# A change to a kernel

A Trainium2 kernel in raw Bass. Each change is traced through the code before it is run; then its result is given, and at the end why.

## The inputs

From the reference program:

~~~python
kernel_name = 'mk_decoder_preln_d4_seqx_r8_5da453'
~~~

The reference program's inputs, by name, type and shape:

~~~text
x: float32 [32, 128, 128]
ctx_1024: float32 [32, 128, 128]
mask_BxS2_ik0: int32 [32, 128]
mask_BxSxS2_fk0: float32 [32, 128, 128]
L0_attn_in_proj_w: float32 [800, 128]
L0_attn_conv_w: float32 [512, 4]
L0_attn_conv_b: float32 [512]
L0_attn_dt_bias: float32 [32]
L0_attn_A_log: float32 [32]
L0_attn_D_skip: float32 [32]
L0_attn_norm_w: float32 [256]
L0_attn_out_proj_w: float32 [128, 256]
L0_attn_ln_w: float32 [128]
L0_attn_ln_b: float32 [128]
L0_xattn_Wq1: float32 [128, 512]
L0_xattn_Wk1: float32 [128, 512]
L0_xattn_Wv1: float32 [128, 512]
L0_xattn_Wk2: float32 [128, 512]
L0_xattn_Wv2: float32 [128, 512]
L0_xattn_Wo: float32 [512, 128]
L0_xattn_bo: float32 [128]
L0_ffn_gate_w: float32 [16, 128]
L0_ffn_gate_bias: float32 [16]
L0_ffn_Wg: float32 [16, 64, 128]
L0_ffn_Wu: float32 [16, 64, 128]
L0_ffn_Wd: float32 [16, 128, 64]
L0_ffn_Ws_g: float32 [128, 128]
L0_ffn_Ws_u: float32 [128, 128]
L0_ffn_Ws_d: float32 [128, 128]
L1_attn_Wc_down: float32 [128, 64]
L1_attn_Wq_up: float32 [64, 128]
L1_attn_Wkv_up: float32 [64, 16]
L1_attn_Wc_proj: float32 [128, 128]
L1_xattn_Wq: float32 [128, 128]
L1_xattn_bq: float32 [128]
L1_xattn_Wk: float32 [128, 128]
L1_xattn_bk: float32 [128]
L1_xattn_Wv: float32 [128, 128]
L1_xattn_bv: float32 [128]
L1_xattn_Wo: float32 [128, 128]
L1_xattn_bo: float32 [128]
L1_ffn_rw1: float32 [128, 128]
L1_ffn_rb1: float32 [128]
L1_ffn_rw2: float32 [128, 8]
L1_ffn_rb2: float32 [8]
L1_ffn_ew1: float32 [8, 128, 256]
L1_ffn_eb1: float32 [8, 256]
L1_ffn_ew2: float32 [8, 256, 128]
L1_ffn_eb2: float32 [8, 128]
L2_attn_wq: float32 [128, 128]
L2_attn_bq: float32 [128]
L2_attn_wk: float32 [128, 128]
L2_attn_bk: float32 [128]
L2_attn_wv: float32 [128, 128]
L2_attn_bv: float32 [128]
L2_xattn_wq: float32 [128, 128]
L2_xattn_wk: float32 [128, 128]
L2_xattn_wv: float32 [128, 128]
L2_xattn_fc_w: float32 [128, 128]
L2_xattn_fc_b: float32 [128]
L2_xattn_rel_table: float32 [511, 16]
L2_ffn_Wr: float32 [128, 8]
L2_ffn_Wu: float32 [7, 128, 512]
L2_ffn_Wg: float32 [7, 128, 512]
L2_ffn_Wd: float32 [7, 512, 128]
L2_ffn_Wu_s: float32 [128, 512]
L2_ffn_Wg_s: float32 [128, 512]
L2_ffn_Wd_s: float32 [512, 128]
L3_attn_key_param: float32 [1, 32, 128]
L3_attn_Wq: float32 [128, 128]
L3_attn_bq: float32 [128]
L3_attn_Wk: float32 [128, 128]
L3_attn_bk: float32 [128]
L3_attn_Wv: float32 [128, 128]
L3_attn_bv: float32 [128]
L3_attn_Wo: float32 [128, 128]
L3_attn_bo: float32 [128]
L3_xattn_Wout: float32 [128, 128]
L3_xattn_bout: float32 [128]
L3_ffn_weight_q: int8 [128, 128]
L3_ffn_weight_scale: float32 [128]
L3_ffn_bias: float32 [128]
~~~

## The kernel

This version passes the check below. Parts that the changes do not touch are left out, as marked.

~~~python
import concourse.bass as bass
import concourse.mybir as mybir
import numpy as np
from contextlib import ExitStack
F32 = mybir.dt.float32
BF16 = mybir.dt.bfloat16
ALU = mybir.AluOpType
ACT = mybir.ActivationFunctionType
AX = mybir.AxisListType
NB = 32
T = 128
D = 128
GROUP = 4
NG = NB // GROUP
BANK = 512
# ... lines 16 to 26 left out
    def sbuf(self, name, shape, dtype=F32):
        return self.ctx.enter_context(self.nc.sbuf_tensor(f"{self.name}_{name}", shape, dtype, side=self.side))
# ... lines 29 to 48 left out
        per, order.n = order.n, 0
# ... lines 50 to 54 left out
def pipelined(eng, order, start, body, per=None):
    start()
    before = order.n if order is not None else 0
# ... lines 58 to 60 left out
        per = base - before if per is None else per
# ... lines 62 to 70 left out
def bcast(ap, shape, axis):
    return ap.unsqueeze(axis).broadcast_to(shape)
def layernorm_stats(nc, dve, order, x, i, stats, moments, pad, count=GROUP):
    for u in range(count):
        last = nc.vector.bn_stats(stats[:, u, :], x[:, i * count + u, :])
# ... lines 76 to 78 left out
        last = nc.vector.bn_aggr(moments[:, u, :], stats[:, u, :])
# ... lines 80 to 86 left out
        last = nc.vector.tensor_scalar(h[:, u, :], x[:, i * count + u, :], moments[:, u, 0:1], rstd[:, u:u + 1],
                                       ALU.subtract, ALU.mult)
    return last
HEADS = 16
HD = D // HEADS
HALF = HEADS // 2
UNITS = 2 * GROUP
QUAD = 32
OWN = 4 * (4 * QUAD + HD)
def attention16_biased(nc, name, x, const, w, at, ctx_t):
    scale = float(HD) ** -0.5
    UNITS16 = 2 * NB
    with ExitStack() as ctx:
        L = Layer(nc, ctx, name, at.side)
# ... lines 101 to 106 left out
        q_t = L.sbuf("q_t", [D, 2, GROUP * T])
# ... lines 108 to 111 left out
        spread = L.sbuf("spread", [D, 4, 4, T])
        bias = L.sbuf("bias", [T, HEADS, T])
# ... lines 114 to 134 left out
        scored = L.sem("scored")
# ... lines 136 to 138 left out
        turned = L.sem("turned")
# ... lines 140 to 148 left out
        TURN_H, QUERIES, KEYS, VALUES, PROJECT = 1, 2, 3, 4, 6
        with nc.Block() as block:
# ... lines 151 to 159 left out
            def _(pe):
# ... lines 161 to 167 left out
                        last = nc.tensor.transpose(p_misc[:, u * T:(u + 1) * T], h[:, u, :], const["ident"][:, :])
# ... lines 169 to 172 left out
                def keys(j):
# ... lines 174 to 188 left out
                def scores(g):
# ... lines 190 to 194 left out
                    for k in range(2):
                        strip = slice(QUAD * (2 * half + k), QUAD * (2 * half + k + 1))
                        last = nc.tensor.matmul(p_score[g % 2][:, k, :, :], q_t[strip, j % 2, u * T:(u + 1) * T],
                                                spread[strip, s % 4, :, :], start=True, stop=True)
                    last.then_inc(scored, 1)
                def transposes(g):
                    pe.wait_ge(expd, g + 1)
                    for bank in range(2):
                        if g >= 1:
                            pe.wait_ge(turned_out, 2 * g + bank - 1)
                        for k in range(4):
                            last = nc.tensor.transpose(p_trans[:, bank, k, :], probs[:, g % 4, 4 * bank + k, :],
                                                       const["ident"][:, :])
                        last.then_inc(turned, 1)
# ... lines 209 to 266 left out
            def _(act):
                act.wait_ge(at.loaded, at.count)
                def copy_h(j):
                    act.wait_ge(trans, j + 1)
                    nc.scalar.copy(h_t[:, :], p_misc[:, :]).then_inc(h_t_ready, 1)
                def copy_queries(j):
                    act.wait_ge(proj, j * 3 + 1)
                    nc.scalar.activation(q_t[:, j % 2, :], p_misc[:, :], ACT.Copy, scale=scale).then_inc(q_ready, 1)
                def copy_keys(j):
                    act.wait_ge(proj, j * 3 + 2)
                    nc.scalar.copy(k_t[:, j % 2, :], p_misc[:, :]).then_inc(k_ready, 1)
                def exponent(g):
                    act.wait_ge(topped, g + 1)
                    for k in range(HALF):
                        last = nc.scalar.activation(probs[:, g % 4, k, :], probs[:, g % 4, k, :], ACT.Exp,
                                                    bias=minus_top[:, g % 4, k:k + 1])
                    last.then_inc(expd, 1)
                def copy_turned(g):
                    if g >= 4:
                        act.wait_ge(weighed, g // 2 - 1)
                    for bank in range(2):
                        act.wait_ge(turned, 2 * g + bank + 1)
# ... lines 289 to 307 left out
            def _(dve):
# ... lines 309 to 323 left out
                def add_bias(g):
                    half = g % 2
                    dve.wait_ge(scored, g + 1)
                    if g >= 4:
                        dve.wait_ge(turned, 2 * (g - 3))
# ... lines 329 to 383 left out
            def _(pool):
                def norm_scale(j):
                    layernorm_rstd(nc, pool, stats_ready, j, const["minus_half"], moments, rstd).then_inc(rstd_ready, 1)
                def spread_keys(s):
                    j, u = divmod(s, GROUP)
                    pool.wait_ge(k_ready, j + 1)
                    if s >= 4:
                        pool.wait_ge(scored, 2 * s - 6)
# ... lines 392 to 401 left out
def attention16_turned(nc, name, x, const, w, at, ctx_t=None, latent=False, causal=False, key_mask=False,
                       qkv_bias=False, out_bias=False):
    scale = float(HD) ** -0.5
    with ExitStack() as ctx:
        L = Layer(nc, ctx, name, at.side)
# ... lines 407 to 413 left out
        q_t = L.sbuf("q_t", [D, 2, GROUP * T])
# ... lines 415 to 428 left out
        scaled_bq = L.sbuf("scaled_bq", [D, 1])
# ... lines 430 to 456 left out
        scored = L.sem("scored")
# ... lines 458 to 476 left out
        TURN_H, LATENT, QUERIES, KEYS, VALUES, PROJECT = 1, 2, 3, 4, 5, 7
        with nc.Block() as block:
# ... lines 479 to 488 left out
            def _(pe):
# ... lines 490 to 497 left out
                        last = nc.tensor.transpose(p_misc[:, u * T:(u + 1) * T], h[:, u, :], const["ident"][:, :])
# ... lines 499 to 505 left out
                def keys(j):
# ... lines 507 to 526 left out
                def scores(b):
# ... lines 528 to 533 left out
                    for i in range(4):
                        out, row = score_buffer(b, i // 2)[:, i % 2, :, :], slice(QUAD * i, QUAD * i + 1)
# ... lines 536 to 540 left out
                    for i in range(4):
                        nc.tensor.matmul(score_buffer(b, i // 2)[:, i % 2, :, :], q_t[strip_of(i), q, tokens(b)],
                                         spread_k[strip_of(i), b % 2, :, :], start=not masks, stop=True).then_inc(scored, 1)
                def turn_top(b):
                    pe.wait_ge(reduced, 2 * b + 2)
                    nc.tensor.transpose(score_buffer(b, 1)[:, 0, 0, :], top[:, b % 2, :, :].rearrange("p h d -> p (h d)"),
                                        const["ident"][:, :]).then_inc(top_turned, 1)
                def turned_scores(b):
                    q = b // GROUP % 2
                    pe.wait_ge(spread_q_ready, b + 1)
                    pe.wait_ge(spread_top_ready, b + 1)
                    if b >= 1:
                        pe.wait_ge(expd, 2 * b)
                    if b + 1 < NB:
                        pe.wait_ge(reduced, 2 * b + 3)
                    if causal:
                        for i in range(4):
                            nc.tensor.matmul(turned_buffer(b, i // 2)[:, i % 2, :, :], causal_b[:, :],
                                             bcast(ident_b[:, :], [T, 4, T], 1), start=True, stop=False)
                    for i in range(4):
                        nc.tensor.matmul(turned_buffer(b, i // 2)[:, i % 2, :, :], k_t[strip_of(i), q, tokens(b)],
                                         spread_q[strip_of(i), b % 2, :, :], start=not causal, stop=False)
                    for i in range(4):
                        nc.tensor.matmul(turned_buffer(b, i // 2)[:, i % 2, :, :], minus[strip_of(i), :],
                                         spread_top[strip_of(i), b % 2, :, :], start=False, stop=True).then_inc(shifted, 1)
# ... lines 566 to 616 left out
            def _(act):
                act.wait_ge(at.loaded, at.count)
                act.wait_ge(setup, 1)
                def copy_prepared(j, step):
                    if j >= NG:
                        return
                    if step == TURN_H:
                        act.wait_ge(trans, j + 1)
                        nc.scalar.copy(h_t[:, :], p_misc[:, :]).then_inc(h_t_ready, 1)
                    if step == LATENT and latent:
                        act.wait_ge(lat_done, j + 1)
                        nc.scalar.copy(lat_t[:, :], p_misc[0:64, :]).then_inc(lat_ready, 1)
                    if step == QUERIES:
# ... lines 630 to 633 left out
                        else:
                            nc.scalar.activation(q_t[:, j % 2, :], p_misc[:, :], ACT.Copy, scale=scale).then_inc(q_ready, 1)
                    if step == KEYS:
                        act.wait_ge(proj, j * 3 + 2)
                        if qkv_bias:
                            nc.scalar.activation(k_t[:, j % 2, :], p_misc[:, :], ACT.Identity, bias=w["bk"][:, 0:1]).then_inc(k_ready, 1)
                        else:
                            nc.scalar.copy(k_t[:, j % 2, :], p_misc[:, :]).then_inc(k_ready, 1)
                def exponentials(b):
                    if b >= 2:
                        act.wait_ge(weighed, b - 1)
                    for half in range(2):
                        act.wait_ge(shifted, 4 * b + 2 * half + 2)
                        bias = {"bias": mask_col[:, b:b + 1]} if key_mask else {}
# ... lines 648 to 661 left out
            def _(dve):
# ... lines 663 to 689 left out
                def reduce(b):
                    for half in range(2):
                        dve.wait_ge(scored, 4 * b + 2 * half + 2)
# ... lines 693 to 719 left out
                    nc.vector.tensor_copy(ident_b[:, :], const["ident"][:, :])
# ... lines 721 to 758 left out
            def _(pool):
                def norm_scale(j):
                    layernorm_rstd(nc, pool, stats_ready, j, const["minus_half"], moments, rstd).then_inc(rstd_ready, 1)
                def spread(b):
                    q = b // GROUP % 2
                    pool.wait_ge(k_ready, b // GROUP + 1)
                    if b >= 2:
                        pool.wait_ge(scored, 4 * b - 4)
# ... lines 767 to 788 left out
def attention8(nc, name, x, const, w, at, ctx_t):
    HEADS8, HD8, KEYS, BLOCKS = 8, 64, 2 * T, 4
    PER = 3 * BLOCKS
    with ExitStack() as ctx:
        L = Layer(nc, ctx, name, at.side)
# ... lines 794 to 800 left out
        q_t = L.sbuf("q_t", [T, 2, BLOCKS, GROUP * T])
        keys = L.sbuf("keys", [T, 2, BLOCKS, GROUP, KEYS])
# ... lines 803 to 819 left out
        scored = L.sem("scored")
# ... lines 821 to 859 left out
        with nc.Block() as block:
# ... lines 861 to 869 left out
            def _(pe):
# ... lines 871 to 880 left out
                        last = nc.tensor.transpose(out[:, u * T:(u + 1) * T], h[:, u, :], const["ident"][:, :])
# ... lines 882 to 896 left out
                def scores(g):
# ... lines 898 to 902 left out
                    for b in (2 * half, 2 * half + 1):
                        for odd in range(2):
                            rows = slice(HD8 * odd, HD8 * (odd + 1))
# ... lines 906 to 908 left out
                    last.then_inc(scored, 1)
                def transposes(g):
                    pe.wait_ge(scaled, g + 1)
                    for pair in range(2):
                        out = ring("probs", g, pair)
                        for k in range(4):
                            last = nc.tensor.transpose(out[:, k * T:(k + 1) * T],
                                                       probs[:, g % 2, 2 * pair + k // 2, (k % 2) * T:(k % 2 + 1) * T],
                                                       const["ident"][:, :])
                        last.then_inc(filled, 1)
# ... lines 919 to 974 left out
            def _(act):
# ... lines 976 to 980 left out
                def copy_h(j):
                    nc.scalar.copy(h_t[:, j % 2, :], ring("h", j)[:, :]).then_inc(evicted, 1)
# ... lines 983 to 1010 left out
                def copy_output(s):
                    if s >= 1:
                        act.wait_ge(added, s)
                    nc.scalar.copy(update[:, :], ring("out", s)[:, 0:D]).then_inc(evicted, 1)
# ... lines 1015 to 1044 left out
            def _(dve):
# ... lines 1046 to 1053 left out
                def find_top(g):
                    dve.wait_ge(scored, g + 1)
# ... lines 1056 to 1058 left out
                    nc.vector.tensor_reduce(minus_top[:, g % 2, :], s, AX.X, ALU.max, negate=True).then_inc(topped, 1)
# ... lines 1060 to 1114 left out
def experts(nc, name, x, const, w, at, kind):
    gated = kind == "groups"
    n_exp = 16 if gated else 8
    per = 1 if gated else 2
# ... lines 1119 to 1121 left out
    PAIRS, ROWS = NG // 2, 2 * GROUP
# ... lines 1123 to 1126 left out
    with ExitStack() as ctx:
        L = Layer(nc, ctx, name, at.side)
# ... lines 1129 to 1159 left out
        p_out = L.psum("p_out", [T, BANK])
# ... lines 1161 to 1176 left out
        spread = L.sem("spread")
# ... lines 1178 to 1195 left out
        with nc.Block() as block:
# ... lines 1197 to 1200 left out
            def _(pe):
# ... lines 1202 to 1208 left out
                        last = nc.tensor.transpose(p_misc[:, u * T:(u + 1) * T], h[:, g % 2, u, :], const["ident"][:, :])
# ... lines 1210 to 1216 left out
                def route_logits(j):
# ... lines 1218 to 1220 left out
                    for n in range(2):
                        source = h_t[:, (2 * j + n) % 4, :] if gated else r1[:, n, :]
                        for u in range(GROUP):
                            row = n * GROUP + u
# ... lines 1225 to 1227 left out
                def turn_weights(g):
# ... lines 1229 to 1233 left out
                    for u in range(GROUP):
                        row = g % 2 * GROUP + u
# ... lines 1236 to 1244 left out
                def gate_step(k):
# ... lines 1246 to 1256 left out
                    if e < n_weights and s % per == 0:
# ... lines 1258 to 1263 left out
                        nc.tensor.matmul(p_spread[n % 2][:, :], pick[:, e, :], parts[:, g % 4, :], start=True, stop=True)\
                            .then_inc(spread, 1)
# ... lines 1266 to 1320 left out
            def _(act):
                act.wait_ge(at.loaded, at.count)
                def copy_h(g):
                    act.wait_ge(trans, g + 1)
                    nc.scalar.copy(h_t[:, g % 4, :], p_misc[:, :]).then_inc(h_t_ready, 1)
                def route_first(g):
                    act.wait_ge(r1_done, g + 1)
                    nc.scalar.activation(r1[:, g % 2, :], p_misc[:, :], ACT.Silu, bias=w["rb1"][:, 0:1]).then_inc(r1_ready, 1)
# ... lines 1329 to 1336 left out
                def copy_parts(g):
# ... lines 1338 to 1340 left out
                    nc.scalar.copy(parts[:, g % 4, :], p_misc[:, :]).then_inc(parts_ready, 1)
                def copy_out(g):
# ... lines 1343 to 1345 left out
                    nc.scalar.copy(out_t[:, :], p_out[:, :]).then_inc(out_t_ready, 1)
# ... lines 1347 to 1354 left out
                for k in range(NS):
# ... lines 1356 to 1359 left out
                    bias = {} if gated else {"bias": w["eb1"][:, k % steps:k % steps + 1]}
                    nc.scalar.activation(act_out[:, k % 4, :], p_gate[k % 2][:, :], ACT.Silu, **bias).then_inc(acted, 1)
# ... lines 1362 to 1380 left out
            def _(dve):
# ... lines 1382 to 1500 left out
                for k in range(NS):
# ... lines 1502 to 1516 left out
                    if e < n_weights:
                        n = g * n_weights + e
                        dve.wait_ge(spread, n + 1)
# ... lines 1520 to 1551 left out
def experts_routed(nc, name, x, const, w, at):
# ... lines 1553 to 1555 left out
    TILES = (NB * T + ROUTED * (T - 1)) // T
    ROWS = TILES * T + NB * T
    NONE = TILES * T
    HB = NB // 2
# ... lines 1560 to 1562 left out
    with ExitStack() as ctx:
        L = Layer(nc, ctx, name, at.side)
# ... lines 1565 to 1582 left out
        earlier = L.sbuf("earlier", [T, NB, NE])
# ... lines 1584 to 1645 left out
        with nc.Block() as block:
# ... lines 1647 to 1666 left out
            def _(pe):
# ... lines 1668 to 1674 left out
                        last = nc.tensor.transpose(p_turn[j % 2][:, u * T:(u + 1) * T], h[:, j * GROUP + u, :], const["ident"][:, :])
# ... lines 1676 to 1712 left out
                        last = nc.tensor.transpose(p_turn[1][:, u * T:(u + 1) * T], out_t[:, u * T:(u + 1) * T], const["ident"][:, :])
# ... lines 1714 to 1732 left out
                def turn_tile(t):
# ... lines 1734 to 1738 left out
                    nc.tensor.transpose(p_turn[0][:, 0:T], tile_h[:, t % LOADS, :], const["ident"][:, :]).then_inc(tile_turned, 1)
# ... lines 1740 to 1780 left out
            def _(act):
                act.wait_ge(at.loaded, at.count)
                def copy_h(j):
                    act.wait_ge(trans, j + 1)
                    nc.scalar.copy(h_t[:, j, :], p_turn[j % 2][:, :]).then_inc(h_t_ready, 1)
# ... lines 1786 to 1789 left out
                def copy_out(j):
# ... lines 1791 to 1793 left out
                    nc.scalar.copy(out_t[:, :], p_turn[0][:, :]).then_inc(out_t_ready, 1)
                def copy_tile(t):
# ... lines 1796 to 1798 left out
                    nc.scalar.copy(tile_t[:, t % 2, :], p_turn[0][:, 0:T]).then_inc(tile_t_ready, 1)
                def copy_hidden(t):
# ... lines 1801 to 1803 left out
                    nc.scalar.copy(hidden_t[:, t % 2, :], p_turn[1][:, :]).then_inc(hidden_t_ready, 1)
# ... lines 1805 to 1835 left out
            def _(dve):
# ... lines 1837 to 1839 left out
                nc.vector.tensor_copy(before_b[:, :], w["before"][:, :])
# ... lines 1841 to 1852 left out
                def route_shift(half):
                    rows = slice(half * HB, (half + 1) * HB)
# ... lines 1855 to 1859 left out
                def route_pick(half):
                    rows = slice(half * HB, (half + 1) * HB)
# ... lines 1862 to 1864 left out
                    nc.vector.tensor_copy(hot_b[:, rows, :], hot[:, rows, :]).then_inc(hot_ready, 1)
# ... lines 1866 to 1980 left out
def attention1(nc, name, x, const, w, at, aps, cross):
    scale = 1.0 / 32.0 if cross else float(D) ** -0.5
    with ExitStack() as ctx:
        L = Layer(nc, ctx, name, at.side)
# ... lines 1985 to 1991 left out
        q_t = L.sbuf("q_t", [D, GROUP * T])
# ... lines 1993 to 2008 left out
        p_out = L.psum("p_out", [T, GROUP, D])
# ... lines 2010 to 2021 left out
        scored = L.sem("scored")
# ... lines 2023 to 2025 left out
        turned = L.sem("turned")
# ... lines 2027 to 2036 left out
        with nc.Block() as block:
            @block.sync
            def _(sp):
                def load_group(j, q):
                    group, columns = bass.ts(j, GROUP), bass.ts(j, GROUP * T)
                    if not isinstance(j, int) or j >= 2:
                        sp.wait_ge(scored, j - 1)
# ... lines 2044 to 2061 left out
            def _(pe):
# ... lines 2063 to 2066 left out
                        last = nc.tensor.transpose(p_misc[:, u * T:(u + 1) * T], h[:, u, :], const["ident"][:, :])
# ... lines 2068 to 2078 left out
                def scores(i, p):
# ... lines 2080 to 2085 left out
                    queries, keys = (h_t, k_t[:, p, :]) if cross else (q_t, k_t[:, 0, :])
# ... lines 2087 to 2089 left out
                    last.then_inc(scored, 1)
                def transposes(j, q):
                    if cross:
                        pe.wait_ge(masked, j + 1)
                    else:
                        pe.wait_ge(expd, j + 1)
                    for u in range(GROUP):
                        last = nc.tensor.transpose(p_trans[:, u * T:(u + 1) * T], probs[:, q, u, :], const["ident"][:, :])
                    last.then_inc(turned, 1)
# ... lines 2099 to 2114 left out
                        last = nc.tensor.transpose(p_q[:, u * T:(u + 1) * T], att[:, u, :], const["ident"][:, :])
# ... lines 2116 to 2142 left out
            def _(act):
                act.wait_ge(at.loaded, at.count)
                def copy_h(j):
                    act.wait_ge(trans, j + 1)
                    nc.scalar.copy(h_t[:, :], p_misc[:, :]).then_inc(h_t_ready, 1)
                def project(j):
# ... lines 2149 to 2151 left out
                    nc.scalar.activation(q_t[:, :], p_q[:, :], ACT.Identity, bias=w["bq"][:, 0:1]).then_inc(q_ready, 1)
                    act.wait_ge(proj, 3 * j + 2)
                    nc.scalar.activation(k_t[:, 0, :], p_k[:, :], ACT.Identity, bias=w["bk"][:, 0:1]).then_inc(k_ready, 1)
                def exponent(i, p):
                    act.wait_ge(shifted, i + 1)
                    nc.scalar.activation(probs[:, p, :, :], probs[:, p, :, :], ACT.Exp, scale=scale).then_inc(expd, 1)
                def copy_turned(j):
                    act.wait_ge(turned, j + 1)
                    nc.scalar.copy(probs_t[:, :], p_trans[:, :]).then_inc(turned_out, 1)
                def copy_att(j):
                    if cross:
                        act.wait_ge(att_turned, j + 1)
                        nc.scalar.copy(att_t[:, :], p_q[:, :]).then_inc(att_t_ready, 1)
# ... lines 2165 to 2181 left out
            def _(dve):
# ... lines 2183 to 2197 left out
                def shift(i, p):
                    dve.wait_ge(scored, i + 1)
# ... lines 2200 to 2202 left out
                def sums(i, p):
                    dve.wait_ge(expd, i + 1)
                    order.then(nc.vector.tensor_reduce(total[:, p, :], probs[:, p, :, :], AX.X, ALU.add))
# ... lines 2206 to 2210 left out
                def divide(j, q):
                    dve.wait_ge(weighed, j + 1)
                    dve.wait_ge(added, j + 1)
                    nc.vector.tensor_tensor(att[:, :, :], p_out[:, :, :], bcast(total[:, q, :], [T, GROUP, D], 2),
# ... lines 2215 to 2250 left out
def state_space(nc, name, x, const, w, at):
    NH, P8, NC = 32, 8, 4
    QH = 8
    QUAD = 32
# ... lines 2255 to 2257 left out
    TAPS = 4
    TILE = 64
    with ExitStack() as ctx:
        L = Layer(nc, ctx, name, at.side)
# ... lines 2262 to 2345 left out
        def group_at(g, step):
            i, off = divmod(g - step, NU)
            return i if off == 0 and 0 <= i < NG else None
# ... lines 2349 to 2352 left out
        with nc.Block() as block:
# ... lines 2354 to 2357 left out
            def _(pe):
# ... lines 2359 to 2363 left out
                def turn_h(k):
                    pe.wait_ge(normed, k + 1)
                    out = ring(slot_of(TURNED, k))
                    for u in range(GROUP):
                        last = nc.tensor.transpose(out[:, 0, u * T:(u + 1) * T], h[:, u, :], const["ident"][:, :])
# ... lines 2369 to 2407 left out
                def turn_x(k, b):
# ... lines 2409 to 2412 left out
                    for u in range(GROUP):
                        last = nc.tensor.transpose((p_b, p_a)[b][:, u * T:(u + 1) * T], conv[:, k % 2, b, u, :],
                                                   const["ident"][:, :])
                    last.then_inc(x_turned, 1)
                def segments(g):
# ... lines 2418 to 2424 left out
                    tile = lambda odd: slice(odd * TILE, (odd + 1) * TILE)
# ... lines 2426 to 2492 left out
            def _(act):
                act.wait_ge(at.w_first, 16 * FIRST_LOADS)
                nc.scalar.activation(neg_a[:, :], w["a_log"][:, :], ACT.Exp).then_inc(rates, 1)
                def copy_h(k):
                    slot = slot_of(TURNED, k)
                    act.wait_ge(filled, slot + 1)
                    nc.scalar.copy(h_t[:, :], p_ring[slot % 2][:, 0, :]).then_inc(evicted, 1)
                def norm_apply(k):
# ... lines 2501 to 2504 left out
                    for u in range(GROUP):
                        last = nc.scalar.activation(h[:, u, :], x[:, k * GROUP + u, :], ACT.Identity, bias=offset[:, u:u + 1],
                                                    scale=rstd[:, u:u + 1])
                    last.then_inc(normed, 1)
                def apply_output(i):
                    act.wait_ge(o_offset_ready, i + 1)
                    for u in range(GROUP):
                        last = nc.scalar.activation(o[:, u, :], o[:, u, :], ACT.Identity, bias=o_offset[:, u:u + 1],
                                                    scale=o_rstd[:, u:u + 1])
                    last.then_inc(o_ready, 1)
                def pad_block(k, c):
# ... lines 2516 to 2520 left out
                    nc.scalar.copy(padded[:, c, :, TAPS - 1:], source)
                    nc.scalar.activation(conv[:, k % 2, c, :, :], source, ACT.Identity, bias=w["conv_b"][:, c:c + 1],
                                         scale=w["conv_w"][:, c, TAPS - 1:TAPS]).then_inc(evicted, 1)
                def time_exp(k):
                    act.wait_ge(dt_in, k + 1)
                    nc.scalar.activation(dt_raw[:, :, :], dt_raw[:, :, :], ACT.Exp, scale=-1.0).then_inc(dt_exp, 1)
                def split_high(k):
                    act.wait_ge(cum_done, k + 1)
                    nc.scalar.copy(high[:, :], p_a[:, :]).then_inc(high_ready, 1)
# ... lines 2530 to 2570 left out
            def _(dve):
# ... lines 2572 to 2574 left out
                def constants():
# ... lines 2576 to 2582 left out
                    for b in range(2):
                        nc.vector.tensor_scalar(skip[:, b, :], const["ident"][:, :], w["d_skip"][:, b:b + 1], None, ALU.mult)
# ... lines 2585 to 2774 left out
def sparse_cross_quantized(nc, name, x, const, w, at, aps):
    S = 32
    ROWS = GROUP * HEADS
    LI = 16
    MAGIC = 12582912.0
    scale = float(HD) ** -0.5
    cross_scale = 1.0 / 32.0
    with ExitStack() as ctx:
        L = Layer(nc, ctx, name, at.side)
        stats = [L.sbuf(f"stats{n}", [T, GROUP, 6]) for n in range(3)]
        moments = [L.sbuf(f"moments{n}", [T, GROUP, 2]) for n in range(3)]
        pad = [L.sbuf(f"pad{n}", [T, 1]) for n in range(3)]
# ... lines 2787 to 2805 stand in the diff
        y_t = L.sbuf("y_t", [D, GROUP * T])
        ctx_k = L.sbuf("ctx_k", [D, 2, GROUP * T])
        ctx_v = L.sbuf("ctx_v", [T, 2, GROUP, D])
        drop = L.sbuf("drop", [T, 2, GROUP, T])
        probs = L.sbuf("probs", [T, GROUP, T])
# ... lines 2811 to 2823 left out
        p_hq = L.psum("p_hq", [T, BANK])
        p_out = L.psum("p_out", [T, GROUP, D])
        p_s = [L.psum(f"p_s{n}", [T, BANK]) for n in range(4)]
# ... lines 2827 to 2836 left out
        scored = L.sem("scored")
        z_ready = L.sem("z_ready")
        tau_ready = L.sem("tau_ready")
        tau_turned = L.sem("tau_turned")
        tau_t_ready = L.sem("tau_t_ready")
        turned = L.sem("turned")
# ... lines 2843 to 2880 left out
        SORTED = len(STEPS)
        SCAN, INVERSE, TAU = SORTED, SORTED + 1, SORTED + 2
        PERIOD = TAU + 1
        BEFORE, BEHIND, IN_CROSS, IN_QUANT = -12, TAU + 1, TAU + 13, TAU + 25
        FIRST, END = BEFORE, (NG - 1) * PERIOD + IN_QUANT + 10
        def group_at(g, step):
# ... lines 2887 to 2893 stand in the diff
                return blocks[:, :, 0:p], blocks[:, :, p:2 * p]
            inner = blocks[:, :, k:2 * p - k].rearrange("p b (m e) -> p b m e", e=2 * k)
            return inner[:, :, :, 0:k], inner[:, :, :, k:2 * k]
        def ends(t, p, k):
            return bass.AP(t.tensor, t.offset, [t.ap[0], [2 * p, ROWS * S // (2 * p)], [2 * p - k, 2], [1, k]])
# ... lines 2899 to 2901 left out
        with nc.Block() as block:
# ... lines 2903 to 2924 left out
            def _(pe):
                pe.wait_ge(at.loaded, at.count)
                nc.tensor.matmul(p_hq[:, 0:S], w["wk"][:, :], w["key_t"][:, :], start=True, stop=True)\
                    .then_inc(kv_done, 1)
                pe.wait_ge(kv_ready, 2)
                nc.tensor.matmul(p_hq[:, 0:D], k_rep[:, :, :], w["wv"][:, :], start=True, stop=True).then_inc(kv_done, 1)
                pe.wait_ge(kv_ready, 3)
                def turn_h(k):
                    pe.wait_ge(normed[SPARSE], k + 1)
                    for u in range(GROUP):
                        last = nc.tensor.transpose(p_hq[:, u * T:(u + 1) * T], h[SPARSE][:, u, :], const["ident"][:, :])
                    last.then_inc(h_turned[SPARSE], 1)
# ... lines 2937 to 2961 stand in the diff
                def project(k):
                    pe.wait_ge(o_of_ready, 4 * (k + 1))
                    for li in range(LI):
                        for hb in range(4):
                            rows = slice(32 * hb, 32 * hb + 32)
                            made = nc.tensor.matmul(p_s[hb][:, 0:T], w["wo"][rows, li, :], o_of[rows, :, li, :],
                                                    start=(li == 0), stop=(li == LI - 1))
                            if li == LI - 1:
                                made.then_inc(projected, 1)
                def turn_out(k):
                    pe.wait_ge(y_t_ready, 4 * (k + 1))
                    for u in range(GROUP):
                        last = nc.tensor.transpose(p_out[:, u, :], y_t[:, u * T:(u + 1) * T], const["ident"][:, :])
                    last.then_inc(out_done, 1)
                def cross_turn_h(k):
# ... lines 2977 to 2979 left out
                    for u in range(GROUP):
                        last = nc.tensor.transpose(p_cross[:, u * T:(u + 1) * T], h[CROSS][:, u, :], const["ident"][:, :])
# ... lines 2982 to 2989 left out
                def cross_transposes(k):
                    pe.wait_ge(cross_masked, k + 1)
                    for u in range(GROUP):
                        last = nc.tensor.transpose(p_cross[:, u * T:(u + 1) * T], probs[:, u, :], const["ident"][:, :])
# ... lines 2994 to 3001 left out
                def turn_att(k):
                    pe.wait_ge(cross_divided, k + 1)
                    for u in range(GROUP):
                        last = nc.tensor.transpose(p_cross[:, u * T:(u + 1) * T], att[:, u, :], const["ident"][:, :])
# ... lines 3006 to 3013 left out
                def turn_quant(k):
# ... lines 3015 to 3017 left out
                    for u in range(GROUP):
                        last = nc.tensor.transpose(p_quant[:, u * T:(u + 1) * T], q[:, u, :], const["ident"][:, :])
# ... lines 3020 to 3023 left out
                    pe.wait_ge(q8_t_ready, k + 1)
                    for u in range(GROUP):
                        last = nc.tensor.matmul(p_quant[:, u * D:(u + 1) * D], q8_t[:, u * T:(u + 1) * T], wq8[:, :],
                                                start=True, stop=True)
                    last.then_inc(quant_out, 1)
# ... lines 3029 to 3037 stand in the diff
                        project(k)
                    if (k := group_at(g, BEHIND + 10)) is not None:
                        turn_out(k)
                    if (k := group_at(g, BEFORE + 3)) is not None:
                        turn_h(k)
# ... lines 3043 to 3063 left out
            def _(act):
                act.wait_ge(kv_ready, 3)
                def norm_apply(layer, k):
                    act.wait_ge(offset_ready[layer], k + 1)
                    if k >= 1:
                        act.wait_ge(rounded if layer == QUANT else h_turned[layer], k)
                    for u in range(GROUP):
                        last = nc.scalar.activation(h[layer][:, u, :], x[:, k * GROUP + u, :], ACT.Identity,
                                                    bias=offset[layer][:, u:u + 1], scale=rstd[layer][:, u:u + 1])
# ... lines 3073 to 3079 stand in the diff
                def copy_weighed(k, b):
                    act.wait_ge(weighed, 4 * k + b + 1)
                    nc.scalar.copy(o_of[:, b, :, :].rearrange("p l t -> p t l"),
                                   p_s[b][:, :].rearrange("p (t l) -> p t l", l=LI)).then_inc(o_of_ready, 1)
                def copy_projected(k, hb):
                    act.wait_ge(projected, 4 * k + hb + 1)
                    nc.scalar.activation(
                        y_t[:, :].rearrange("p (u b q o) -> p b u q o", u=GROUP, b=4, q=4)[:, :, :, hb, :],
                        p_s[hb][:, 0:T].rearrange("p (b u o) -> p b u o", b=4, u=GROUP),
                        ACT.Identity, bias=w["bo"][:, 0:1]).then_inc(y_t_ready, 1)
                def copy_h(k):
                    act.wait_ge(h_turned[SPARSE], k + 1)
# ... lines 3092 to 3102 stand in the diff
                    src, dst = step_buffers(k, n)
                    act.wait_ge(stepped, len(KEEPS) * k + m + 1)
                    if m >= 1:
                        act.wait_ge(kept, len(KEEPS) * k + m)
                    nc.scalar.copy(ends(dst, half, gap), ends(src, half, gap)).then_inc(kept, 1)
                def cross_copy_h(k):
                    act.wait_ge(h_turned[CROSS], k + 1)
                    nc.scalar.copy(h_t[CROSS][:, :], p_cross[:, :]).then_inc(h_t_ready[CROSS], 1)
                def exponent(k):
# ... lines 3112 to 3114 left out
                    for u in range(GROUP):
                        last = nc.scalar.activation(probs[:, u, :], p_cross[:, u * T:(u + 1) * T], ACT.Exp, bias=minus_top[:, u:u + 1],
                                                    scale=cross_scale, accum_out=total[:, u:u + 1])
                    last.then_inc(cross_expd, 1)
                def cross_copy_turned(k):
                    act.wait_ge(cross_turned, k + 1)
                    nc.scalar.copy(probs_t[:, :], p_cross[:, :]).then_inc(cross_turned_out, 1)
                def divide(k):
# ... lines 3123 to 3126 left out
                    for u in range(GROUP):
                        last = nc.scalar.activation(att[:, u, :], p_cross[:, u * D:(u + 1) * D], ACT.Copy, scale=total[:, u:u + 1])
                    last.then_inc(cross_divided, 1)
                def copy_att(k):
                    act.wait_ge(att_turned, k + 1)
                    nc.scalar.copy(att_t[:, :], p_cross[:, :]).then_inc(att_t_ready, 1)
# ... lines 3133 to 3135 left out
                def copy_quant(k):
                    act.wait_ge(q_turned, k + 1)
                    nc.scalar.copy(q8_t[:, :], p_quant[:, :]).then_inc(q8_t_ready, 1)
                def scale_output(k):
# ... lines 3140 to 3142 left out
                    for u in range(GROUP):
                        last = nc.scalar.activation(out8[:, u, :], p_quant[:, u * D:(u + 1) * D], ACT.Copy, scale=scale8[:, u:u + 1])
                    last.then_inc(quant_scaled, 1)
                for g in range(FIRST, END):
                    for n in KEEPS:
                        if (k := group_at(g, n)) is not None:
                            keep_ends(k, n)
# ... lines 3150 to 3156 stand in the diff
                        if (k := group_at(g, BEHIND + 9 + b // 2)) is not None:
                            copy_projected(k, b)
                    if (k := group_at(g, BEFORE + 3)) is not None:
                        norm_apply(SPARSE, k)
                    if (k := group_at(g, BEFORE + 4)) is not None:
# ... lines 3162 to 3188 left out
            def _(dve):
# ... lines 3190 to 3196 left out
                def constants():
                    dve.wait_ge(at.loaded, at.count)
                    nc.vector.tensor_scalar(scaled_bq[:, :], w["bq"][:, :], scale, None, ALU.mult)
# ... lines 3200 to 3203 left out
                    dve.wait_ge(kv_done, 1)
                    order.then(nc.vector.tensor_scalar(k_t[:, :], p_hq[:, 0:S], w["bk"][:, 0:1], None, ALU.add))
                    nc.vector.tensor_copy(k_rep[:, :, :], bcast(k_t[:, :], [D, 4, S], 1)).then_inc(kv_ready, 1)
                    nc.vector.tensor_tensor(keys[:, :, :], bcast(k_t[:, :], [D, HEADS, S], 1),
                                            bcast(const["head_of"][:, :], [D, HEADS, S], 2), ALU.mult)
# ... lines 3209 to 3215 stand in the diff
                            vals_of[rows, :, 32 * hb:32 * hb + HD],
                            vals[rows, :].rearrange("p (b q e) -> p b q e", b=4, e=HD)[:, :, hb, :])
                    last.then_inc(kv_ready, 1)
                def sort(k, n):
                    if n == 0:
                        dve.wait_ge(z_ready, GROUP * (k + 1))
# ... lines 3222 to 3234 left out
                sums, ranked = step_buffers(0, SORTED - 1)
                def scan(k):
                    dve.wait_ge(kept, len(KEEPS) * (k + 1))
                    order.then(nc.vector.tensor_tensor_scan(flat(sums), flat(starts[:, :, :]), flat(ranked), 0.0, ALU.mult, ALU.add))
                def inverse():
# ... lines 3240 to 3246 stand in the diff
                    order.then(nc.vector.tensor_tensor(rows_of(k), rows_of(k), p_out[:, :, :], ALU.add))
                def cross_top(k):
                    dve.wait_ge(cross_scored, k + 1)
                    order.then(nc.vector.tensor_reduce(minus_top[:, :], by_token(p_cross[:, :]), AX.X, ALU.max, negate=True))
                    nc.vector.tensor_scalar(minus_top[:, :], minus_top[:, :], cross_scale, None, ALU.mult).then_inc(cross_topped, 1)
# ... lines 3252 to 3261 left out
                def largest(k):
                    dve.wait_ge(mag_ready, k + 1)
                    order.then(nc.vector.tensor_reduce(amax[:, :], mag[:, :, :], AX.X, ALU.max))
# ... lines 3265 to 3280 left out
                for g in range(FIRST, END):
# ... lines 3282 to 3290 left out
                    if (k := group_at(g, BEHIND + 11)) is not None:
# ... lines 3292 to 3353 left out
TABLE = [
    (0, "ident", "ident", 0, False),
# ... lines 3356 to 3450 left out
def lay_out(a):
# ... lines 3452 to 3454 left out
    o["ident"] = np.eye(T, dtype=np.float32)
# ... lines 3456 to 3458 left out
    o["head_of"] = c(np.repeat(np.eye(HEADS, dtype=np.float32), HD, axis=0))
# ... lines 3460 to 3464 left out
    o["l1_wk"] = np.tile(a["L1_attn_Wkv_up"][:, :HD], (1, HEADS))
    o["l1_wv"] = np.tile(a["L1_attn_Wkv_up"][:, HD:], (1, HEADS))
# ... lines 3467 to 3479 left out
    rows = lambda e: c((of_parts * np.pad(e, ((0, 32 - e.shape[0]), (0, 0), (0, 0)))[None]).reshape(T, *e.shape[1:]))
    o["pick8"] = rows(np.repeat(np.eye(8, dtype=np.float32)[:, :, None], T, axis=2))
    o["before"] = np.triu(np.ones((T, T), np.float32), 1)
    o["tile_no"] = np.arange(38, dtype=np.float32).reshape(1, 38)
    o["l0f_pick"] = rows(np.repeat(np.eye(16, dtype=np.float32), 64, axis=1).reshape(16, 8, T))
# ... lines 3485 to 3487 left out
        both = np.concatenate([a[f"L0_ffn_W{n}"].reshape(8, T, D), a[f"L0_ffn_{s}"][None]])
        o[f"l0f_w{n}"] = c(both.transpose(2, 0, 1))
    both = np.concatenate([a["L0_ffn_Wd"].transpose(0, 2, 1).reshape(8, T, D), a["L0_ffn_Ws_d"].T[None]])
# ... lines 3491 to 3498 left out
        both = np.concatenate([a[f"L2_ffn_W{n}"], a[f"L2_ffn_W{n}_s"][None]])
        o[f"l2f_w{n}"] = c(both.transpose(1, 0, 2).reshape(D, 32, T))
    both = np.concatenate([a["L2_ffn_Wd"], a["L2_ffn_Wd_s"][None]])
# ... lines 3502 to 3545 left out
CONST = ("ident", "minus_half", "head_of", "slot_of", "falling4", "falling8", "falling16")
def claim(nc, aps, ctx, layer, side, const):
    tiles, jobs = {}, []
    for of, key, name, parts, wide in TABLE:
# ... lines 3550 to 3561 left out
        jobs.append((t[tuple(slice(None) for _ in t.shape)], src))
    if layer == 7:
        tiles["rel"] = ctx.enter_context(nc.sbuf_tensor("w7_rel", [T, HEADS, T], F32, side=side))
        for head in range(HEADS):
            jobs.append((tiles["rel"][:, head, :], bass.AP(aps["rel_table"].tensor, head * 511 + 128, [[1, T], [1, T]])))
    return tiles, jobs
def build(nc, aps):
    with ExitStack() as ctx:
        x = ctx.enter_context(nc.sbuf_tensor("x_res", [T, NB, D], F32, side="left"))
        const = {}
# ... lines 3572 to 3580 left out
        def store(sp, i):
            if i is None:
                sp.wait_ge(done, 16 * NG)
            else:
                group = slice(i * GROUP, (i + 1) * GROUP)
# ... lines 3586 to 3588 left out
        tiles, jobs = {}, {}
        tiles[0], jobs[0] = claim(nc, aps, held[0], 0, sides[0], const)
# ... lines 3591 to 3606 left out
def kernel(**inputs):
# ... lines 3608 to 3610 left out
    used = {row[2] for row in TABLE} | {"x", "ctx_t", "ctx", "drop", "rel_table"}
# ... lines 3612 to 3614 left out
        array = np.ascontiguousarray(arrays[name])
# ... lines 3616 to 3621 left out
~~~

## The check

Each version is built for the chip and then run in the instruction-level simulator with its race detector on. The run must end, and the outputs must be finite and agree with the reference within bounds. A version can fail by a data race, a semaphore race, a deadlock, NaN or inf, wrong values, a read of memory that it has not written, or a refusal by the build. The simulator fills memory that was never written with NaN and refuses most reads of bytes that still belong to an earlier tile.

## Change 1, to the kernel above

~~~diff
--- before.py
+++ after.py
@@ -2787,19 +2787,19 @@
         rstd = [L.sbuf(f"rstd{n}", [T, GROUP]) for n in range(3)]
         h = [L.sbuf(f"h{n}", [T, GROUP, D]) for n in range(3)]
         h_t = [L.sbuf(f"h_t{n}", [D, GROUP * T]) for n in range(2)]
-        q_t = L.sbuf("q_t", [D, GROUP * T])
+        q_t = L.sbuf("q_t", [D, 2, GROUP * T])
         scaled_bq = L.sbuf("scaled_bq", [D, 1])
         k_t = L.sbuf("k_t", [D, S])
         k_rep = L.sbuf("k_rep", [D, 4, S])
         keys = L.sbuf("keys", [D, HEADS, S])
         vals = L.sbuf("vals", [T, D])
         vals_of = L.sbuf("vals_of", [T, 4, T])
-        z = L.sbuf("z", [T, 2, ROWS, S])
+        z = L.sbuf("z", [T, ROWS, S])
         srt = [L.sbuf(f"srt{n}", [T, ROWS, S]) for n in range(2)]
         starts = L.sbuf("starts", [T, ROWS, S])
-        minus_tau = L.sbuf("minus_tau", [T, 2, ROWS])
-        tau_t = L.sbuf("tau_t", [HEADS, GROUP * T])
-        spread = L.sbuf("spread", [HEADS, HEADS, S])
+        minus_tau = L.sbuf("minus_tau", [T, GROUP, 4, S])
+        tau_t = L.sbuf("tau_t", [T, GROUP * T])
+        spread = L.sbuf("spread", [T, 4, S])
         offset = [L.sbuf(f"offset{n}", [T, GROUP]) for n in range(3)]
         a_t = L.sbuf("a_t", [T, 4, GROUP * T])
         o_of = L.sbuf("o_of", [T, 4, LI, S])
@@ -2887,7 +2887,7 @@
             k, off = divmod(g - step, PERIOD)
             return k if off == 0 and 0 <= k < NG else None
         def step_buffers(k, n):
-            return (srt[(n - 1) % 2][:, :, :] if n else z[:, k % 2, :, :]), srt[n % 2][:, :, :]
+            return (srt[(n - 1) % 2][:, :, :] if n else z[:, :, :]), srt[n % 2][:, :, :]
         def pairs(t, p, k):
             blocks = t.rearrange("p r s -> p (r s)").rearrange("p (b e) -> p b e", e=2 * p)
             if k == p:
@@ -2937,25 +2937,26 @@
                 def queries(k):
                     pe.wait_ge(h_t_ready[SPARSE], k + 1)
                     nc.tensor.matmul(p_hq[:, :], w["wq"][:, :], h_t[SPARSE][:, :], start=True, stop=True).then_inc(proj, 1)
+                strip = lambda b: slice(32 * b, 32 * b + 32)
                 def scores(k):
                     pe.wait_ge(q_ready, k + 1)
                     for u in range(GROUP):
-                        nc.tensor.matmul(p_s[u][:, :], q_t[:, u * T:(u + 1) * T], keys[:, :, :], start=True, stop=True)\
+                        nc.tensor.matmul(p_s[u][:, :], q_t[:, k % 2, u * T:(u + 1) * T], keys[:, :, :], start=True, stop=True)\
                             .then_inc(scored, 1)
                 def turn_tau(k):
                     pe.wait_ge(tau_ready, k + 1)
                     for u in range(GROUP):
-                        last = nc.tensor.transpose(p_out[0:HEADS, u, :], minus_tau[:, k % 2, u * HEADS:(u + 1) * HEADS], const["ident"][:, :])
+                        last = nc.tensor.transpose(p_out[:, u, :], minus_tau[:, u, :, :], const["ident"][:, :])
                     last.then_inc(tau_turned, 1)
-                def transposes(k, b):
+                def turned_scores(k):
                     pe.wait_ge(tau_t_ready, k + 1)
                     pe.wait_ge(z_ready, GROUP * min(k + 2, NG))
-                    nc.tensor.matmul(p_s[b][:, :], spread[:, 4 * b:4 * b + 4, :], tau_t[:, :], start=True, stop=False)
-                    for u in range(GROUP):
-                        row = u * HEADS + 4 * b
-                        last = nc.tensor.matmul(p_s[b][:, u * T:(u + 1) * T], z[:, k % 2, row:row + 4, :], const["ident"][:, :],
-                                                start=False, stop=(u == GROUP - 1))
-                    last.then_inc(turned, 1)
+                    for b in range(4):
+                        nc.tensor.matmul(p_s[b][:, :], keys[strip(b), 4 * b:4 * b + 4, :], q_t[strip(b), k % 2, :],
+                                         start=True, stop=False)
+                    for b in range(4):
+                        nc.tensor.matmul(p_s[b][:, :], spread[strip(b), :, :], tau_t[strip(b), :], start=False, stop=True)\
+                            .then_inc(turned, 1)
                 def weigh(k, b):
                     pe.wait_ge(turned_out, 4 * k + b + 1)
                     nc.tensor.matmul(p_s[b][:, :], vals_of[:, b, :], a_t[:, b, :], start=True, stop=True).then_inc(weighed, 1)
@@ -3029,9 +3030,9 @@
                 for g in range(FIRST, END):
                     if (k := group_at(g, BEHIND)) is not None:
                         turn_tau(k)
+                    if (k := group_at(g, BEHIND + 1)) is not None:
+                        turned_scores(k)
                     for b in range(4):
-                        if (k := group_at(g, BEHIND + 1 + b)) is not None:
-                            transposes(k, b)
                         if (k := group_at(g, BEHIND + 3 + b)) is not None:
                             weigh(k, b)
                     if (k := group_at(g, BEHIND + 8)) is not None:
@@ -3073,7 +3074,7 @@
                     last.then_inc(normed[layer], 1)
                 def copy_tau(k):
                     act.wait_ge(tau_turned, k + 1)
-                    nc.scalar.copy(tau_t[:, :], p_out[0:HEADS, :, :]).then_inc(tau_t_ready, 1)
+                    nc.scalar.copy(tau_t[:, :], p_out[:, :, :]).then_inc(tau_t_ready, 1)
                 def clip_turned(k, b):
                     act.wait_ge(turned, 4 * k + b + 1)
                     nc.scalar.activation(a_t[:, b, :], p_s[b][:, :], ACT.Relu).then_inc(turned_out, 1)
@@ -3092,11 +3093,11 @@
                     nc.scalar.copy(h_t[SPARSE][:, :], p_hq[:, :]).then_inc(h_t_ready[SPARSE], 1)
                 def copy_queries(k):
                     act.wait_ge(proj, k + 1)
-                    nc.scalar.activation(q_t[:, :], p_hq[:, :], ACT.Identity, bias=scaled_bq[:, 0:1], scale=scale)\
+                    nc.scalar.activation(q_t[:, k % 2, :], p_hq[:, :], ACT.Identity, bias=scaled_bq[:, 0:1], scale=scale)\
                         .then_inc(q_ready, 1)
                 def copy_scores(k, u):
                     act.wait_ge(scored, GROUP * k + u + 1)
-                    nc.scalar.copy(z[:, k % 2, u * HEADS:(u + 1) * HEADS, :], p_s[u][:, :]).then_inc(z_ready, 1)
+                    nc.scalar.copy(z[:, u * HEADS:(u + 1) * HEADS, :], p_s[u][:, :]).then_inc(z_ready, 1)
                 def keep_ends(k, n):
                     m = KEEPS.index(n)
                     half, gap = STEPS[n]
@@ -3150,7 +3151,7 @@
                     if (k := group_at(g, BEHIND + 1)) is not None:
                         copy_tau(k)
                     for b in range(4):
-                        if (k := group_at(g, BEHIND + 2 + b)) is not None:
+                        if (k := group_at(g, BEHIND + 2 + b // 2)) is not None:
                             clip_turned(k, b)
                         if (k := group_at(g, BEHIND + 4 + b)) is not None:
                             copy_weighed(k, b)
@@ -3209,7 +3210,10 @@
                     order.then(nc.vector.memset(vals_of[:, :, :], 0.0))
                     dve.wait_ge(kv_done, 2)
                     order.then(nc.vector.tensor_tensor(vals[:, :], p_hq[:, 0:D], w["bv"][:, :], ALU.add))
-                    nc.vector.tensor_copy(spread[:, :, :], bcast(const["ident"][0:HEADS, 0:HEADS], [HEADS, HEADS, S], 2))
+                    nc.vector.memset(minus_tau[:, :, :, :].rearrange("p u b i -> p (u b i)"), 0.0)
+                    for b in range(4):
+                        rows = slice(32 * b, 32 * b + 32)
+                        nc.vector.tensor_copy(spread[rows, :, :], bcast(const["ident"][rows, 32 * b:32 * b + 4], [32, 4, S], 2))
                     for hb in range(4):
                         rows = slice(32 * hb, 32 * hb + 32)
                         last = nc.vector.tensor_copy(
@@ -3240,7 +3244,8 @@
                     order.then(nc.vector.scalar_tensor_tensor(ranked, sums, 1.0, bcast(w["inv"][:, :], [T, ROWS, S], 1),
                                                               ALU.subtract, ALU.mult))
                 def threshold(k):
-                    nc.vector.tensor_reduce(minus_tau[:, k % 2, :], ranked, AX.X, ALU.max, negate=True).then_inc(tau_ready, 1)
+                    nc.vector.tensor_reduce(minus_tau[:, :, :, 0:4].rearrange("p u b i -> p (u b) i"),
+                                            ranked.rearrange("p (n i) e -> p n i e", i=4), AX.X, ALU.max, negate=True).then_inc(tau_ready, 1)
                     dve.wait_ge(tau_ready, k + 1)
                 def add_output(k):
                     dve.wait_ge(out_done, k + 1)
~~~

### Trace

**1. Hunks, in the diff's order.**
- Allocations: `q_t` doubles to [D, 2, 512]. `z` loses its two slots. `minus_tau` becomes [T, 4, 4, 32], `tau_t` becomes [128, 512], `spread` becomes [128, 4, 32].
- `step_buffers`: step 0 reads the single `z`.
- PE: `scores` reads `q_t[:, k % 2, ...]`. `turn_tau` transposes 128 columns into all partitions of `p_out`. `transposes(k, b)` becomes `turned_scores(k)`, writing `p_s[0..3]` from `keys`, `q_t`, `spread`, `tau_t`.
- PE loop: `turned_scores(k)` at BEHIND+1 replaces four calls at BEHIND+1+b.
- ACT: `copy_tau` covers 128 partitions. `copy_queries` uses slot k % 2. `copy_scores` writes the single `z`. `clip_turned` moves to BEHIND+2+b//2.
- DVE: a memset of `minus_tau`, four quadrant copies into `spread`, and a `threshold` that writes columns 0:4 of each 32.

**2. Space.** Bytes per partition: `q_t` +2048, `z` −8192, `minus_tau` 512 to 2048, `spread` 2048 to 512, `tau_t` unchanged. The sum is −6144, so space cannot run out through this change.

**3. Is the turned product the same matrix?** `keys` is `k_t` times `head_of`, and `head_of` repeats each head over 8 rows. Heads 4b..4b+3 are nonzero only on rows 32b..32b+31, which is `strip(b)`. For b=2 these are heads 8..11 and rows 64..95. The lhsT is [32, 4*32] and the rhs is `q_t[strip(b), k % 2, :]`, [32, 512]. The output is [128, 512] with rows (head, s) and columns (u, t), the layout the old z transposes gave. The dropped rows contributed only zeros, so at most rounding changes.

**4. Does tau land on the right rows?** Input rows of `ranked` are u*16+head. With `i=4`, n = 4u+b, and the output `"p u b i -> p (u b) i"` has strides 128 and 32, which merge to step 32, count 16. Row 27 (u=1, head 11) gives n=6, i=3, hence `minus_tau[:, 1, 2, 3]`. Its transpose is on partition 67 of `p_out[:, 1, :]`. `spread[64:96, 3, :]` copies ident column 67, which is one on row 67 only. The product adds −tau of head 11 to rows 96..127 of bank 2, where head 11 sits. The values match.

**5. Unwritten bytes in `minus_tau`?** The transpose reads all 128 columns, while `threshold` writes 16 of them. The memset covers all 512 elements, before the `vals_of` copies whose last increments `kv_ready`, and PE waits for 3. VectorE is a strict FIFO, so that later increment also covers the memset and the `spread` copies. The memset overlaps the later reduce on the same queue, but waits such as `z_ready` and `kept` and a whole sort lie between. All four quadrants of `spread` are written, each copy starting in one quadrant for source and destination.

**6. PSUM groups and row tiles.** PE issues starts on banks 0,1,2,3, then finishes on 0,1,2,3. Each bank has its own group, so no start clears another's bits. The Trainium skill's PSUM page says that different row tiles must not write one bank at once. Here bank b gets only row tile b in both matmuls, since `keys`, `q_t`, `spread` and `tau_t` all start at 32b. The later full-array `weigh(k, b)` on that bank waits for `turned_out`, and hence for the clip that waited for `turned`. Each operand pair shares its start partition, and 512 columns fill exactly one bank.

**7. Single `z`: can `copy_scores(k+1)` overwrite z before `sort(k, 0)` has read it?** `STEPS` has its definition left out. The bitwise shape of `pairs` with S=32 suggests 15 steps, thus TAU=17, PERIOD=18, BEHIND=18. Sort step 0 of group k is at g=18k. The copy for k+1 comes after norm, turn and projection from BEFORE+3 on, so near 18k+12 or later. ACT itself has no new wait in `copy_scores`. It does run `keep_ends(k, n)` earlier, with `act.wait_ge(stepped, len(KEEPS) * k + m + 1)`. The first step whose gap differs from its half is about n=2, at 18k+2. That increment follows step 0 on the DVE queue. The overwrite is therefore behind the read. The removed PE reader of `z` needs no cover.

**8. Single `minus_tau`: `threshold(k+1)` against `turn_tau(k)`.** The write is at 18k+35. DVE has BEHIND+11 at 18k+29, where `add_output(k)` fits, with `dve.wait_ge(out_done, k + 1)`. `turn_out(k)` follows `turn_tau(k)` on PE, and matmuls complete in program order. For k=0 this is 29 before 35, and for k=6, 137 before 143. The read is finished.

**9. `q_t` slots.** `turned_scores(k)` reads slot k % 2 at 18k+19. `copy_queries(k+1)` writes the other slot. `copy_queries(k+2)` waits `proj` k+3, from a PE matmul near 18k+28, after that read on PE. One slot would have been overwritten too early; two suffice.

**10. `tau_t` and `p_out`.** `copy_tau(k+1)` waits for `tau_turned` k+2, issued after `turned_scores(k)` on PE. `turn_tau(k+1)` waits for `tau_ready` k+2, which follows `add_output(k)` on DVE, so the wider write to `p_out` does not meet its reader. `turn_out(k)` needs `y_t_ready`, behind `copy_tau(k)` on ACT.

**11. `p_s`, counts and deadlock.** `turned_scores(k)` waits `z_ready` 4*min(k+2, 8): 8 for k=0, 20 for k=3, 32 for k=7. All four copies of group k+1 have left the banks. `turned` rises 4 per group, in order, and clip b waits 4k+b+1. Clips at 18k+20 and 18k+21 follow PE work at 18k+19, which needs `copy_tau` at ACT 18k+19. `weigh(k, b)` at 21+b waits for clips at 20 and 21. No cycle appears. `a_t` is rewritten only after `turned` of the next group, behind `weigh(k, b)` on PE.

**12. Operand form.** `minus_tau[:, u, :, :]` goes to `transpose` as [128, 4, 32] with output [128, 128]. Its free dims are contiguous, and `matmul` already takes such stationary operands. Every other printed transpose passes two dims, one through a rearrange. Whether the builder tests rank in `transpose` is not printed, so this remains a small doubt for the build.

**13. Weighing.** No fault was found in values, initialisation, slots or counts. The riskiest new access is the single `z`, closed by the `stepped` wait in `keep_ends`; next is the single `minus_tau`, closed by `out_done`. The forecast is a pass, with the residual risk in the three-dimensional transpose operand and the unprinted step table.

Verdict before the run: it passes the check (chance of passing: 80 in 100).

### Result

The version passed the check. It also gave the right result on a Trainium2 chip.

## Why change 1 passed

A near version failed with a data race:

~~~text
PsumBankConflict: PSUM bank conflict (core 0): PE WRITE(l9_p_s1) and the earlier PE WRITE(l9_p_s1) both use PSUM bank 3, partitions 0-31, and nothing orders them: the earlier instruction is PE instruction #11281 and engine PE is only synchronized with PE instructions through #11279. PSUM collision: two Tensor Engine matmuls from different row tiles (stationary operands at SBUF partitions 32 and 0, tiling mode 32x128) write the same PSUM bank quadrant (partitions 0-127 and 0-127) without ordering. The PE array runs different row tiles of one tiling mode concurrently; on trn2 this is NRT error 1004 (PSUM_COLLISION) at 4 or more fp32 columns per matmul and silently wrong sums at 1-2 columns.
[cut]
~~~

From that version to this one:

~~~diff
--- before.py
+++ after.py
@@ -2941,11 +2941,7 @@
                 def scores(k):
                     pe.wait_ge(q_ready, k + 1)
-                    for turn in range(4):
-                        for b in range(4):
-                            u = (b + turn) % GROUP
-                            made = nc.tensor.matmul(p_s[u][:, b * T:(b + 1) * T], q_t[strip(b), k % 2, u * T:(u + 1) * T],
-                                                    keys[strip(b), 4 * b:4 * b + 4, :], start=True, stop=True)
-                            if turn == 3:
-                                made.then_inc(scored, 1)
+                    for u in range(GROUP):
+                        nc.tensor.matmul(p_s[u][:, :], q_t[:, k % 2, u * T:(u + 1) * T], keys[:, :, :], start=True, stop=True)\
+                            .then_inc(scored, 1)
                 def turn_tau(k):
                     pe.wait_ge(tau_ready, k + 1)
@@ -3101,5 +3097,5 @@
                         .then_inc(q_ready, 1)
                 def copy_scores(k, u):
-                    act.wait_ge(scored, 4 * (k + 1))
+                    act.wait_ge(scored, GROUP * k + u + 1)
                     nc.scalar.copy(z[:, u * HEADS:(u + 1) * HEADS, :], p_s[u][:, :]).then_inc(z_ready, 1)
                 def keep_ends(k, n):
~~~

The rule, stated by the message and by the Trainium skill's PSUM page, is that two matmuls from different row tiles of one tiling mode must not write one PSUM bank quadrant unordered. The new `turned_scores` slices its contraction into 32-row strips, so it is where this could most easily break. Both of its matmuls on `p_s[b]` take operands at `strip(b)`: `keys` with `q_t`, then `spread` with `tau_t`. Bank b therefore sees only the row tile starting at 32b, and queue order is enough within that tile.

`scores` keeps the rule another way. `keys[:, :, :]` and `q_t[:, k % 2, ...]` contract over all 128 rows, one matmul per bank.

The near version split `scores` into strips and rotated the banks with `u = (b + turn) % GROUP`. At turn 0, b=1 it wrote `p_s[1]` from rows starting at 32. At turn 1, b=0 it wrote `p_s[1]` from rows starting at 0. That is likely the reported pair: `l9_p_s1`, partitions 32 and 0. Their columns differ, `T` to `2 * T` and 0 to `T`, but the rule goes by bank quadrant, and no semaphore stood between them. Its copy waited for `4 * (k + 1)`, which ordered the reader but not the two writers. The full-row form signals each bank as it finishes, matching `GROUP * k + u + 1`.

The trace in hindsight. Step 6 decided it: it applied the row-tile rule and matched each strip to its bank. Its counts and those of steps 2, 4, 8 and 11 recount correctly: −6144 bytes, partition 67, steps 137 before 143, and `z_ready` waits of 8, 20 and 32. Step 7 rested on left-out lines (`STEPS` and the `stepped` increments) and guessed 15 steps; steps 8 and 9 use that period, and step 8 also assumes the unprinted call of `add_output`. The pass settles step 12's doubt about the three-dimensional transpose operand, and shows no race on the single `z` or the single `minus_tau`.

To carry over. When a matmul's contraction is cut into 32-row strips, list for each PSUM bank every strip that writes it; different row tiles of one tiling mode in one bank quadrant need ordering even when their columns are disjoint.
